# A change to a kernel

A Trainium2 kernel in raw Bass. Each change is traced through the code before it is run; then its result is given, and at the end why.

## The inputs

From the reference program:

~~~python
kernel_name = 'mk_perceiver_d2_seqx_r4_7ed8b7'
~~~

The reference program's inputs, by name, type and shape:

~~~text
x: float32 [16, 64, 256]
ctx_768: float32 [16, 1601, 192]
mask_BxS_bf1: bool [16, 64]
mask_BxS2_bf1: bool [16, 1601]
L0_xattn_Wq: float32 [256, 256]
L0_xattn_bq: float32 [256]
L0_xattn_Wk: float32 [192, 256]
L0_xattn_bk: float32 [256]
L0_xattn_Wv: float32 [192, 256]
L0_xattn_bv: float32 [256]
L0_xattn_Wo: float32 [256, 256]
L0_xattn_bo: float32 [256]
L0_attn_Wh: float32 [256, 256]
L0_attn_bh: float32 [256]
L0_attn_Wq: float32 [256, 256]
L0_attn_bq: float32 [256]
L0_attn_Wk: float32 [256, 256]
L0_attn_bk: float32 [256]
L0_attn_Wv: float32 [256, 256]
L0_attn_bv: float32 [256]
L0_attn_beta: float32 [256]
L0_attn_ln_w: float32 [256]
L0_attn_ln_b: float32 [256]
L0_attn_Wo: float32 [256, 256]
L0_attn_bo: float32 [256]
L0_ffn_gate_w: float32 [16, 256]
L0_ffn_w_gate: float32 [16, 256, 128]
L0_ffn_w_up: float32 [16, 256, 128]
L0_ffn_w_down: float32 [16, 128, 256]
L0_ffn_ws_gate: float32 [256, 128]
L0_ffn_ws_up: float32 [256, 128]
L0_ffn_ws_down: float32 [128, 256]
L1_xattn_Wq: float32 [256, 128]
L1_xattn_Wk: float32 [192, 128]
L1_xattn_Wv: float32 [192, 256]
L1_xattn_W_film_in: float32 [256, 512]
L1_xattn_b_film_in: float32 [512]
L1_xattn_W_film_out: float32 [256, 512]
L1_xattn_b_film_out: float32 [512]
L1_xattn_g_norm_in: float32 [256]
L1_xattn_b_norm_in: float32 [256]
L1_xattn_g_norm_out: float32 [256]
L1_xattn_b_norm_out: float32 [256]
L1_xattn_g_ffn: float32 [256]
L1_xattn_b_ffn: float32 [256]
L1_xattn_W1: float32 [256, 1024]
L1_xattn_b1: float32 [1024]
L1_xattn_W2: float32 [1024, 256]
L1_xattn_b2: float32 [256]
L1_xattn_log_dt: float32 [256]
L1_xattn_A_re: float32 [256, 64]
L1_xattn_A_im: float32 [256, 64]
L1_xattn_C_re: float32 [256, 64]
L1_xattn_C_im: float32 [256, 64]
L1_xattn_D_skip: float32 [256]
L1_xattn_mod_gate: float32 []
L1_attn_q_w: float32 [256, 256]
L1_attn_k_w: float32 [256, 256]
L1_attn_v_w: float32 [256, 256]
L1_attn_w1: float32 [32, 256]
L1_attn_w2: float32 [1024, 32]
L1_attn_conv_w: float32 [1024, 3]
L1_attn_bt_w: float32 [32, 256]
L1_attn_bt_b: float32 [32]
L1_attn_o_w: float32 [256, 512]
L1_attn_omega: float32 [1, 1, 1, 2]
L1_attn_phi: float32 [1, 1, 1, 2]
L1_ffn_gate_w: float32 [256, 8]
L1_ffn_w1: float32 [8, 256, 1024]
L1_ffn_w2: float32 [8, 1024, 256]
~~~

## The kernel

This version passes the check below. Parts that the changes do not touch are left out, as marked.

~~~python
from contextlib import ExitStack
import concourse.bass as bass
from concourse import mybir
ALU = mybir.AluOpType
ACT = mybir.ActivationFunctionType
AX = mybir.AxisListType
F32 = mybir.dt.float32
U32 = mybir.dt.uint32
U8 = mybir.dt.uint8
ds = bass.ds
P = 128
B, T, D = 16, 64, 256
TILES = B * T // P
KD = D // P
C, CH = 192, 96
NK = 1601
KC = -(-NK // P)
# ... lines 18 to 23 left out
class Core:
# ... lines 25 to 27 left out
        self.ident = ctx.enter_context(nc.sbuf_tensor("ident", [P, P], F32))
# ... lines 29 to 32 left out
        self.zero = ctx.enter_context(nc.sbuf_tensor("zero_column", [P, 1], F32))
# ... lines 34 to 37 left out
        for sem, value in waits:
# ... lines 39 to 41 left out
    def sem(self, name):
        return self.ctx.enter_context(self.nc.semaphore(name))
# ... lines 44 to 46 left out
            def sem(name):
                taken.append(stack.enter_context(self.nc.semaphore(name)))
                return taken[-1]
# ... lines 50 to 61 left out
    def __init__(self, sem, eng, base=0):
        self.sem, self.eng, self.base, self.n = sem, eng, base, 0
    def step(self, ins):
        ins.then_inc(self.sem, 1)
        self.n += 1
# ... lines 67 to 70 left out
    def link(self, ins):
        self.step(ins)
        self.wait()
class LayerNorm:
    def __init__(self, core, stack, name, transposed=True, source=None, affine=None):
        self.core, self.name = core, name
        self.source, self.affine = source or core.x, affine
        nc = core.nc
        sb = lambda n, s: stack.enter_context(nc.sbuf_tensor(f"{name}_ln_{n}", s, F32))
        self.stats = sb("stats", [P, TILES, 6])
        self.mv = sb("mean_var", [P, TILES, 2])
# ... lines 82 to 159 left out
def cross_attention(core):
    nc, ins, ps, flat = core.nc, core.ins, core.psum, core.flat
    DH, PAIRS = 16, 8
    with ExitStack() as stack:
        sb = lambda n, s: stack.enter_context(nc.sbuf_tensor(f"xa_{n}", s, F32))
        sem = lambda n: core.sem(f"xa_{n}")
# ... lines 166 to 171 left out
        pair_mask = sb("pair_mask", [P, 2])
# ... lines 173 to 176 left out
        prob = sb("prob", [P, 2, NK])
        probT = sb("probT", [P, KC, P])
# ... lines 179 to 182 left out
        oT = sb("oT", [P, 2, 2, T])
# ... lines 184 to 189 left out
        max_step, max_ready = sem("max_step"), sem("max_ready")
        e_lo, e_hi = sem("exp_lo"), sem("exp_hi")
        t_ps, t_act, t_dve = sem("probs_turned"), sem("probT_by_act"), sem("probT_by_dve")
        pv_done, sum_step, o_ready = sem("pv_done"), sem("sum_step"), sem("o_ready")
        o_turned, oT_ready, y_ps, x_done = sem("o_turned"), sem("oT_ready"), sem("y_in_psum"), sem("x_done")
# ... lines 195 to 387 left out
    nc, ins, ps = core.nc, core.ins, core.psum
    PAIRS = TILES // 2
    with ExitStack() as stack:
        sb = lambda n, s: stack.enter_context(nc.sbuf_tensor(f"la_{n}", s, F32))
        sem = lambda n: core.sem(f"la_{n}")
# ... lines 393 to 396 left out
        gain, bias = sb("gain", [P, D]), sb("bias", [P, D])
# ... lines 398 to 404 left out
        stats, mv, std = sb("stats", [P, 2, 6]), sb("mv", [P, 2, 2]), sb("std", [P, 2])
# ... lines 406 to 411 left out
        step, var_ready, std_ready, gated = sem("vector_step"), sem("var_ready"), sem("std_ready"), sem("gated")
        affine = sem("affine_step")
        turned, gT_ready, y_ps, x_done = sem("gated_turned"), sem("gT_ready"), sem("y_in_psum"), sem("x_done")
# ... lines 415 to 550 left out
def experts_top2(core):
    nc, ins, ps = core.nc, core.ins, core.psum
    E, M, SCALE = 16, 128, 2.5
    with ExitStack() as stack:
        sb = lambda n, s, t=F32: stack.enter_context(nc.sbuf_tensor(f"m2_{n}", s, t))
        sem = lambda n: core.sem(f"m2_{n}")
# ... lines 557 to 561 left out
        top, at = sb("top", [P, TILES, 8]), sb("at", [P, TILES, 8], U32)
# ... lines 563 to 571 left out
        r_ps, r_sb, step, made = sem("router_in_psum"), sem("scores_ready"), sem("route_step"), sem("index_made")
        gu_ps, silu_sb, hid_sb, y_ps, x_done = sem("gate_up_in_psum"), sem("silu_ready"), sem("hidden_ready"), sem("y_in_psum"), sem("x_done")
# ... lines 574 to 693 left out
        self.core = core
# ... lines 695 to 780 left out
        sb = lambda n, s: stack.enter_context(nc.sbuf_tensor(f"powers_{n}", s, F32))
# ... lines 782 to 813 left out
def topk_attention(core, xn, cT, ln):
    nc, ins, ps, flat = core.nc, core.ins, core.psum, core.flat
    H, DH, PAIRS, TOP = 4, 32, 2, 32
    MASKED, TAKEN = 1e30, -3e38
    with ExitStack() as stack:
        sb = lambda n, s, t=F32: stack.enter_context(nc.sbuf_tensor(f"tk_{n}", s, t))
        sem = lambda n: core.sem(f"tk_{n}")
# ... lines 821 to 827 left out
        s, left = sb("scores", [P, 2, NK]), sb("left", [P, 2, NK])
# ... lines 829 to 836 left out
        w_loaded, q_ps, q_sb, qw_ps, qw_sb = sem("weights_loaded"), sem("q_in_psum"), sem("q_ready"), sem("qw_in_psum"), sem("qw_ready")
        tm_ready, fold_ready, qwt_ready, mask_ready = sem("token_mask"), sem("fold_ready"), sem("qw_tile_ready"), sem("mask_ready")
        ctx_loaded = [sem(f"ctx_loaded{i}") for i in range(2)]
        s_ps, s_sb, step, picked, top_ready = sem("scores_in_psum"), sem("scores_ready"), sem("pick_step"), sem("picked"), sem("top_ready")
        c_done, e_done, a_ready, scale_ready = sem("cT_ready"), sem("exp_done"), sem("attn_ready"), sem("scale_ready")
        t_ps, t_sb, c_ps, cs_ready, f_ps, f_sb = sem("attn_turned"), sem("attnT_ready"), sem("c_in_psum"), sem("c_scaled"), sem("c_folded"), sem("folded_ready")
# ... lines 843 to 926 left out
            def weigh(i, h, g):
                n = 4 * i + 2 * h + g
                pe.wait_ge(a_ready, n + 1)
                pe.wait_ge(cs_ready, n)
                pe.wait_ge(f_sb, n)
                for c in (KC - 1, *range(KC - 1)):
                    mm = nc.tensor.transpose(flat[0:width(c), TCOL + c * P:TCOL + (c + 1) * P],
                                             e_all[:, c * P:c * P + width(c)], core.ident[:])
                    if c in (KC - 1, KC - 2):
                        mm.then_inc(t_ps, 1)
                pe.wait_ge(t_sb, 2 * n + 2)
                for c in range(KC):
                    mm = nc.tensor.matmul(flat[:, CCOL:CCOL + C], aT[0:width(c), c, :], ctx[0:width(c), h, c, :],
                                          start=(c == 0), stop=(c == KC - 1))
                mm.then_inc(c_ps, 1)
                pe.wait_ge(cs_ready, n + 1)
                for c in range(2):
                    mm = nc.tensor.matmul(ps[0:CH, 4, c * T:(c + 1) * T], cs[:, c * CH:(c + 1) * CH], fold[:],
                                          start=True, stop=True)
                mm.then_inc(f_ps, 1)
# ... lines 947 to 1031 left out
def filtered_ffn(core, xn, cT, kernel):
    nc, ins, ps = core.nc, core.ins, core.psum
    HID = 1024
    NT = TILES * P
    with ExitStack() as stack:
        sb = lambda n, s: stack.enter_context(nc.sbuf_tensor(f"ff_{n}", s, F32))
        sem = lambda n: core.sem(f"ff_{n}")
# ... lines 1039 to 1042 left out
        gain, bias = sb("gain", [P, D]), sb("bias", [P, D])
# ... lines 1044 to 1048 left out
        step, conv, y_ready = sem("step"), [sem(f"filtered{k}") for k in range(KD)], sem("y_ready")
        y_ps, xt_ready, h_ps, h_sb, f_ps, f_done, affine = sem("y_turned"), sem("xt_ready"), sem("hidden_in_psum"), sem("hidden_ready"), sem("ffn_in_psum"), sem("ffn_added"), sem("affine")
        with ExitStack() as inner:
# ... lines 1052 to 1054 left out
            def _(sp):
                for dst, n in ((params, "params"), (gate, None), (wv, "wv"), (wf, "film"), (film_bias, "film_bias"),
                               (w1, "w1"), (w2, "w2"), (b1, "b1"), (b2, "b2")):
                    src = ins["ff_" + n] if n else ins["ff_gate"].broadcast_to([P, 1])
# ... lines 1059 to 1100 left out
            def _(dve):
# ... lines 1102 to 1113 left out
                batch = lambda a, k: a[:, k, :].rearrange("p (b t) -> p b t", b=B)
# ... lines 1115 to 1146 left out
        with ExitStack() as inner:
# ... lines 1148 to 1173 left out
            def _(act):
                ln.scalar(act)
                g = 0
                for n in range(2):
                    for j in range(HID // P):
                        act.wait_ge(h_ps, g + 1)
                        nc.scalar.activation(hid[:, j, n * 512:(n + 1) * 512], ps[:, 4 + g % 4, :], ACT.Gelu,
                                             bias=b1[:, j:j + 1]).then_inc(h_sb, 1)
# ... lines 1182 to 1188 left out
        with ExitStack() as inner:
# ... lines 1190 to 1195 left out
            def _(dve):
# ... lines 1197 to 1201 left out
                c.link(nc.vector.tensor_tensor(ln.xn[:], ln.xn[:], wide(bias), ALU.add))
                c.link(nc.vector.tensor_tensor(core.x[:], core.x[:], ln.xn[:], ALU.add))
def filtered_cross_attention(core):
    nc = core.nc
    with ExitStack() as stack:
        ln = LayerNorm(core, stack, "tk")
        cT = stack.enter_context(nc.sbuf_tensor("cT", [CH, 2, TILES * P], F32))
        topk_attention(core, ln.xn, cT, ln)
        filtered_ffn(core, ln.xn, cT, core.filter.kernel)
def path_attention(core):
    nc, ins, ps, flat = core.nc, core.ins, core.psum, core.flat
    G, NT = 4, TILES * P
    LEVELS = (2, 4, 8, 16, 32)
    with ExitStack() as stack:
        sb = lambda n, s: stack.enter_context(nc.sbuf_tensor(f"pa_{n}", s, F32))
        sem = lambda n: core.sem(f"pa_{n}")
        w, wb, q, k = (sb(n, [P, G, NT]) for n in ("w", "wb", "q", "k"))
        v2 = sb("v2", [P, B, P])
        wo = sb("wo", [P, KD, 2, D])
        upper, mincl = sb("upper", [P, P]), sb("minus_upper_incl", [P, P])
        same = sb("same_block", [P, P])
# ... lines 1223 to 1228 stand in the diff
        with ExitStack() as inner:
            ln = LayerNorm(core, inner, "pa")
            isb = lambda n, s: inner.enter_context(nc.sbuf_tensor(f"pa_{n}", s, F32))
            w1, w2 = isb("w1", [P, KD, 32]), isb("w2", [32, 2, G, P])
            w32 = isb("w32", [32, NT])
# ... lines 1234 to 1240 left out
            step, p_ps, p_sb = sem("step"), sem("proj_in_psum"), sem("proj_ready")
            l_ps, l_sb, r_ps, r_sb = sem("low_in_psum"), sem("low_ready"), sem("raw_in_psum"), sem("raw_ready")
# ... lines 1243 to 1246 left out
            SLABS = [("k", k), ("q", q), ("beta", wb)]
            @block.sync
            def _(sp):
                for dst, n in ((w1, "w1"), (w2, "w2"), (conv, "conv"), (bb, "beta_bias"), (wv, "wv"), (wo, "wo")):
                    sp.dma_start(dst[:], ins["pa_" + n]).then_inc(w_loaded, 16)
# ... lines 1252 to 1256 left out
            def _(pool):
# ... lines 1258 to 1264 left out
                select(upper[:], [[1, P]], -1, -1, 0.0)
                select(mincl[:], [[1, P]], 0, -1, 0.0)
                select(first[:], [[-1, P]], -1, 1, 0.0)
                for h in range(2):
                    rows = slice(T * h, T * h + T)
                    select(below[rows, :], [[-1, T]], -1, 1, 0.0)
                    select(causal[rows, :], [[-1, T]], 0, 1, -1e30)
# ... lines 1272 to 1275 left out
                same_blocks(2, same[:])
                c.link(g.tensor_tensor(firstT[:], same[:], upper[:], ALU.mult))
                c.link(g.tensor_scalar(firstT[:], firstT[:], -1.0, None, ALU.mult))
                c.link(g.tensor_tensor(first[:], same[:], first[:], ALU.mult))
                c.link(g.tensor_scalar(first[:], first[:], -1.0, None, ALU.mult))
                for n, s in enumerate(LEVELS):
                    m = levelT[:, n, :]
                    same_blocks(2 * s, m)
# ... lines 1284 to 1289 stand in the diff
            def _(pe):
                ln.tensor(pe)
                pe.wait_ge(w_loaded, 6 * 16)
                for n in range(2):
                    pe.wait_ge(ln.xnT_ready, 2 * n + 2)
# ... lines 1295 to 1313 left out
                for g in range(G):
                    if g:
                        pe.wait_ge(r_sb, 4 * g)
                    for a in range(2):
                        for n in range(2):
                            nc.tensor.matmul(ps[:, 2 * a + n, :], w2[:, a, g, :], w32[:, n * 512:(n + 1) * 512],
                                             start=True, stop=True).then_inc(r_ps, 1)
# ... lines 1321 to 1326 left out
                pe.wait_ge(r_sb, 16)
# ... lines 1328 to 1338 left out
            def _(act):
                ln.scalar(act)
                for n in range(2):
                    act.wait_ge(l_ps, n + 1)
                    nc.scalar.activation(w32[:, n * 512:(n + 1) * 512], ps[0:32, 4 + n, :], ACT.Copy).then_inc(l_sb, 1)
                act.wait_ge(w_loaded, 6 * 16)
                m = 0
                for g in range(G):
                    for a in range(2):
                        for n in range(2):
                            act.wait_ge(r_ps, 4 * g + 2 * a + n + 1)
                            act.wait_ge(c_done, 2 * g)
                            nc.scalar.activation(raw[:, a, n * 512:(n + 1) * 512], ps[:, 2 * a + n, :],
                                                 ACT.Copy).then_inc(r_sb, 1)
                    for _ in range(3):
                        kind, dst = SLABS[m // G]
                        for n in range(2):
                            act.wait_ge(p_ps, 2 * m + n + 1)
                            o = dst[:, m % G, n * 512:(n + 1) * 512]
                            if kind == "beta":
                                nc.scalar.activation(o, ps[:, 6 + n, :], ACT.Sigmoid, bias=bb[:, m % G:m % G + 1]).then_inc(p_sb, 1)
                            else:
                                nc.scalar.activation(o, ps[:, 6 + n, :], ACT.Copy).then_inc(p_sb, 1)
                        m += 1
                    act.wait_ge(c_done, 2 * g + 2)
                    nc.scalar.activation(ab[:], ab[:], ACT.Silu, bias=core.zero[:]).then_inc(s_done, 1)
                    for n in range(2):
                        act.wait_ge(n_ps, 2 * g + n + 1)
                        nc.scalar.activation(ab[:, 0, n * 512:(n + 1) * 512], ps[:, 4 + n, :], ACT.Sqrt,
                                             bias=eps[:]).then_inc(n_sb, 1)
                for n in range(4):
                    act.wait_ge(v_ps, n + 1)
                    nc.scalar.activation(v2[:, 4 * n:4 * n + 4, :].rearrange("p b c -> p (b c)"), ps[:, n, :],
                                         ACT.Copy).then_inc(v_sb, 1)
            @block.vector
            def _(dve):
# ... lines 1375 to 1381 left out
                for g in range(G):
                    dve.wait_ge(r_sb, 4 * g + 4)
                    dve.wait_ge(n_used, g)
                    for a in range(2):
                        src, o = by(raw[:, a, :]), by(ab[:, a, :])
                        c.link(v.tensor_scalar(o, src, conv[:, a, g, 2:3], None, ALU.mult))
                        c.link(v.scalar_tensor_tensor(o[:, :, 1:T], src[:, :, 0:T - 1], conv[:, a, g, 1:2], o[:, :, 1:T],
                                                      ALU.mult, ALU.add))
                        v.scalar_tensor_tensor(o[:, :, 2:T], src[:, :, 0:T - 2], conv[:, a, g, 0:1], o[:, :, 2:T],
                                               ALU.mult, ALU.add).then_inc(c_done, 1)
                    dve.wait_ge(s_done, g + 1)
                    wide = lambda a: a.unsqueeze(1).broadcast_to([P, B, T])
# ... lines 1394 to 1396 left out
                    c.link(v.tensor_tensor(wg, wg, ab[:, 1, :], ALU.add))
                    v.tensor_tensor(ab[:, 1, :], wg, wg, ALU.mult).then_inc(sq_done, 1)
                    dve.wait_ge(n_sb, 2 * g + 2)
                    c.link(v.reciprocal(ab[:, 0, :], ab[:, 0, :]))
                    v.tensor_tensor(wg, wg, ab[:, 0, :], ALU.mult).then_inc(n_used, 1)
# ... lines 1402 to 1536 stand in the diff
                        for r in range(2):
                            mm = mmul(ps[:, t, 0:D], oT[:, c, r, t * P:(t + 1) * P],
                                      wo[:, c, r, :], start=(c + r == 0), stop=(c + r == 2))
# ... lines 1540 to 1613 stand in the diff
                                    ALU.add).then_inc(y_done, 1)
def expert_choice(core):
    nc, ins, ps = core.nc, core.ins, core.psum
    E, HID, CAP = 8, 1024, 16
    J, SLOTS = HID // P, B * CAP
    NT, PER = TILES * P, SLOTS // TILES
    with ExitStack() as stack:
        sb = lambda n, s, t=F32: stack.enter_context(nc.sbuf_tensor(f"ec_{n}", s, t))
        sem = lambda n: core.sem(f"ec_{n}")
# ... lines 1623 to 1628 left out
        top = sb("top", [E, B, 8])
# ... lines 1630 to 1638 left out
        made, g_ps, step, shifted, e_done, p_ready = (sem(n) for n in ("made", "scores_in_psum", "step", "shifted", "exp_done", "p_ready"))
        pt_ps, pt_sb, slot_ready, st_ps, hot_ready, weighted = (sem(n) for n in ("p_turned", "pT_ready", "slots_ready", "slots_turned", "hot_ready", "hot_weighted"))
        xin_ps, xin_sb, h_ps, h_sb, y_ps, y_sb = (sem(n) for n in ("xin_in_psum", "xin_ready", "hidden_in_psum", "hidden_ready", "y_in_psum", "y_ready"))
# ... lines 1642 to 1644 left out
        def _(sp):
            def load(e, s):
                sp.dma_start(w1[:, s], ins["ec_w1"][ds(e, 1)].rearrange("a p k n -> p (a k) n")).then_inc(e_loaded[s], 16)
                sp.dma_start(w2[:, s], ins["ec_w2"][ds(e, 1)].rearrange("a p j n -> p (a j) n")).then_inc(e_loaded[s], 16)
# ... lines 1649 to 1651 left out
            with sp.Fori(0, E // 2 - 1) as i:
                for s in range(2):
                    sp.wait_ge(y_ps, 2 * (2 * i + s) + 2)
# ... lines 1655 to 1665 left out
        def _(pe):
            mmul = nc.tensor.matmul
# ... lines 1668 to 1757 left out
        def _(dve):
# ... lines 1759 to 1762 left out
            logits = ps[:, 4, 0:TILES * E].rearrange("p (t e) -> p t e", e=E)
# ... lines 1764 to 1796 left out
        core = Core(nc, ctx, ins)
        start(core)
        core.filter = None
# ... lines 1800 to 1886 left out
def kernel(**inputs):
# ... lines 1888 to 1892 left out
    for name, a in laid_out({k: np.asarray(v) for k, v in inputs.items()}, np).items():
        a = np.ascontiguousarray(a)
        arrays[f"in_{name}"] = a
        ins[name] = nc.dram_tensor(f"in_{name}", a.shape, mybir.dt.from_np(a.dtype), kind="ExternalInput").ap()
# ... lines 1897 to 1901 left out
~~~

## The check

Each version is built for the chip and then run in the instruction-level simulator with its race detector on. The run must end, and the outputs must be finite and agree with the reference within bounds. A version can fail by a data race, a semaphore race, a deadlock, NaN or inf, wrong values, a read of memory that it has not written, or a refusal by the build. The simulator fills memory that was never written with NaN and refuses most reads of bytes that still belong to an earlier tile.

## Change 1, to the kernel above

~~~diff
--- before.py
+++ after.py
@@ -1223,6 +1223,8 @@
         levelT = sb("levelT", [P, len(LEVELS), P])
         first, firstT = sb("minus_first", [P, P]), sb("minus_firstT", [P, P])
         below, causal = sb("below", [P, T]), sb("causal", [P, T])
+        upper_c, first_c, firstT_c, ident_c = (sb(n, [P, T]) for n in
+            ("upper_compact", "minus_first_compact", "minus_firstT_compact", "ident_compact"))
         pair_mask = sb("pair_mask", [P, 2])
         masks, chained = sem("masks"), sem("mask_step")
         proj_done = sem("projected")
@@ -1284,6 +1286,11 @@
                     c.link(g.tensor_tensor(m, m, same[:], ALU.subtract))
                     c.link(g.tensor_tensor(same[:], m, same[:], ALU.add))
                     c.link(g.tensor_tensor(m, m, upper[:], ALU.mult))
+                c.link(g.tensor_tensor(mincl[:], mincl[:], same[:], ALU.mult))
+                for compact, full in ((upper_c, upper), (first_c, first), (firstT_c, firstT), (ident_c, core.ident)):
+                    for h in range(2):
+                        rows = slice(T * h, T * h + T)
+                        c.link(g.tensor_copy(compact[rows, :], full[rows, rows]))
                 same_blocks(16, blocks[:])
                 g.memset(same[:], 0.0).then_inc(masks, 1)
             @block.tensor
@@ -1402,135 +1409,197 @@
                 dve.wait_ge(p_sb, 24)
                 dve.wait_ge(n_used, G)
                 v.scalar_tensor_tensor(wb[:], wb[:], 2.0, w[:], ALU.mult, ALU.mult).then_inc(b_done, 1)
-        mt = sb("mt", [P, G, 4, P])
+        mt = sb("mt", [P, G, 4, T])
         cT = sb("cT", [P, 2, G, 4, P])
-        inv, invT, x = sb("inv", [P, G, 4, P]), sb("invT", [P, G, 4, P]), sb("x", [P, G, 4, P])
+        inv, invT, x = sb("inv", [P, G, 4, T]), sb("invT", [P, G, 4, T]), sb("x", [P, G, 4, T])
+        invT_bd, x_bd = sb("invT_bd", [P, G, 4, 2, T]), sb("x_bd", [P, G, 4, 2, T])
+        moving = sb("moving", [P, 4, G, T])
         wt, wbt, qt = (sb(n, [P, G, 2, T]) for n in ("wt", "wbt", "qt"))
         kt, vt = sb("kt", [P, G, T]), sb("vt", [P, P])
         rhs, sol = sb("rhs", [P, G, 4, T]), sb("sol", [P, G, 4, T])
+        y, z = sb("y", [P, G, 4, T]), sb("z", [P, G, 4, T])
         qwn = sb("qwn", [P, G, 4, P])
         prob = sb("prob", [P, 16, T])
         mx, den = sb("mx", [P, 16]), sb("den", [P, 16])
         probT = sb("probT", [P, 8, P])
         o = sb("o", [P, 16, 16])
         oT = sb("oT", [P, KD, 2, NT])
-        built, mt_ps, m_ps, mt_sb, m_sb, start_sb = (sem(n) for n in ("built", "mt_in_psum", "m_in_psum", "mt_ready", "m_ready", "start_ready"))
-        qw_ps, qw_sb, r_ps, r_sb = (sem(n) for n in ("qw_in_psum", "qw_ready", "rhs_in_psum", "rhs_ready"))
-        level_ready, x_ps, x_sb, t_ps, t_sb = (sem(n) for n in ("level_ready", "x_in_psum", "x_ready", "inv_in_psum", "inv_ready"))
-        sol_ps, sol_sb, log_ps, log_sb = (sem(n) for n in ("sol_in_psum", "sol_ready", "logits_in_psum", "logits_ready"))
-        sm_step, shifted, e_done, den_ready, pt_ps, pt_sb, o_ps, o_sb, ot_ps, ot_sb = (sem(n) for n in
-            ("softmax_step", "shifted", "exp_done", "den_ready", "prob_turned", "probT_ready", "o_in_psum", "o_ready", "o_turned", "oT_ready"))
-        y_ps, y_done, inv_step = sem("y_in_psum"), sem("y_done"), sem("inv_step")
+        zeroed, moving_ready, w_bd, qk_ready, vt_ready = (sem(n) for n in
+            ("zeroed", "moving_ready", "w_block_diagonal", "qk_ready", "vt_ready"))
+        m_ps, m_sb, inv_step, start_sb, bd_start = (sem(n) for n in
+            ("m_in_psum", "m_ready", "inv_step", "start_ready", "bd_start_ready"))
+        qr_ps, qr_sb, level_ready = sem("qw_rhs_in_psum"), sem("qw_rhs_ready"), sem("level_ready")
+        x_ps, x_sb, bd_by_act, t_ps, inv_sb, t_done = (sem(n) for n in
+            ("x_in_psum", "x_ready", "bd_by_act", "inv_in_psum", "inv_ready", "inv_update_done"))
+        first_ps, first_sb, z_ps, z_sb, w_ps, sol_sb = (sem(n) for n in
+            ("first_in_psum", "first_ready", "z_in_psum", "z_ready", "second_in_psum", "sol_ready"))
+        log_ps, log_sb, max_step, shifted, e_done, sum_step, den_ready = (sem(n) for n in
+            ("logits_in_psum", "logits_ready", "max_step", "shifted", "exp_done", "sum_step", "den_ready"))
+        pt_ps, pt_sb, o_ps, o_sb, ot_ps, ot_sb, y_ps, y_done = (sem(n) for n in
+            ("prob_turned", "probT_ready", "o_in_psum", "o_ready", "o_turned", "oT_ready", "y_in_psum", "y_done"))
         NL = len(LEVELS)
+        NI = NL - 1
+        half = (slice(0, T), slice(T, P))
         with ExitStack() as inner:
             block = inner.enter_context(nc.Block())
             four = lambda m: m.unsqueeze(1).broadcast_to([P, 4, m.shape[-1]])
             strip = lambda j: slice(32 * j, 32 * j + 32)
+            pairs = lambda m: m.rearrange("p (r c) -> p r c", r=2).unsqueeze(1).broadcast_to([P, 4, 2, T])
+            both = lambda m: m.unsqueeze(2).broadcast_to([P, 4, 2, T])
+            split = lambda m: m.rearrange("p j (r c) -> p j r c", r=2)
+            lo = lambda n: ps[:, n, 0:4 * T].rearrange("p (j c) -> p j c", j=4)
+            hi = lambda n: ps[:, n, 4 * T:8 * T].rearrange("p (j c) -> p j c", j=4)
             @block.gpsimd
             def _(pool):
                 g_ = nc.gpsimd
-                with pool.Fori(0, B) as b:
-                    pool.wait_ge(log_ps, G * b)
-                    pool.wait_ge(o_ps, b)
+                g_.memset(invT_bd[:], 0.0).then_inc(zeroed, 1)
+                g_.memset(x_bd[:], 0.0).then_inc(zeroed, 1)
+                def batch(b):
                     cols = ds(b * T, T)
-                    g_.tensor_copy(kt[:], k[:, :, cols]).then_inc(built, 1)
-                    for dst, src in ((wt, w), (wbt, wb), (qt, q)):
+                    pool.wait_ge(moving_ready, b + 1)
+                    for n, dst in enumerate((wt, wbt)):
                         for r in range(2):
-                            g_.tensor_tensor(dst[:, :, r, :], src[:, :, cols],
+                            g_.tensor_tensor(dst[:, :, r, :], moving[:, n],
                                              pair_mask[:, r:r + 1].unsqueeze(2).broadcast_to([P, G, T]), ALU.mult
-                                             ).then_inc(built, 1)
-                    g_.tensor_copy(vt[:], v2[:, ds(b, 1), :].rearrange("p a c -> p (a c)")).then_inc(built, 1)
+                                             ).then_inc(w_bd, 1)
                     for g in range(G):
-                        pool.wait_ge(m_sb, G * b + g + 1)
-                        g_.tensor_tensor(inv[:, g], inv[:, g], four(core.ident[:]), ALU.add).then_inc(start_sb, 1)
-                        pool.wait_ge(mt_sb, G * b + g + 1)
-                        g_.tensor_tensor(invT[:, g], mt[:, g], four(firstT[:]), ALU.mult).then_inc(inv_step, 1)
-                        g_.tensor_tensor(cT[:, 0, g], mt[:, g], four(levelT[:, 0, :]), ALU.mult).then_inc(level_ready, 1)
+                        pool.wait_ge(m_sb, 2 * (G * b + g + 1))
+                        g_.tensor_tensor(inv[:, g], inv[:, g], four(ident_c[:]), ALU.add)
+                        g_.tensor_tensor(invT[:, g], mt[:, g], four(firstT_c[:]), ALU.mult).then_inc(inv_step, 1)
+                        g_.tensor_tensor(split(cT[:, 0, g]), both(mt[:, g]), pairs(levelT[:, 0, :]), ALU.mult
+                                         ).then_inc(level_ready, 1)
                         pool.wait_ge(inv_step, G * b + g + 1)
-                        g_.tensor_tensor(invT[:, g], invT[:, g], four(core.ident[:]), ALU.add).then_inc(start_sb, 1)
+                        g_.tensor_tensor(invT[:, g], invT[:, g], four(ident_c[:]), ALU.add).then_inc(start_sb, 1)
                     for n in range(1, NL):
                         for g in range(G):
                             if n >= 2:
-                                pool.wait_ge(x_ps, G * (NL * b + n - 2) + g + 1)
-                            g_.tensor_tensor(cT[:, n % 2, g], mt[:, g], four(levelT[:, n, :]), ALU.mult).then_inc(level_ready, 1)
+                                pool.wait_ge(x_ps, G * (NI * b + n - 2) + g + 1)
+                            g_.tensor_tensor(split(cT[:, n % 2, g]), both(mt[:, g]), pairs(levelT[:, n, :]), ALU.mult
+                                             ).then_inc(level_ready, 1)
+                        if n == 1:
+                            for r in range(2):
+                                g_.tensor_tensor(qt[:, :, r, :], q[:, :, cols],
+                                                 pair_mask[:, r:r + 1].unsqueeze(2).broadcast_to([P, G, T]), ALU.mult
+                                                 ).then_inc(qk_ready, 1)
+                            g_.tensor_copy(kt[:], k[:, :, cols]).then_inc(qk_ready, 1)
+                    g_.tensor_copy(vt[:], v2[:, ds(b, 1), :].rearrange("p a c -> p (a c)")).then_inc(vt_ready, 1)
+                batch(0)
+                with pool.Fori(1, B) as b:
+                    batch(b)
             @block.tensor
             def _(pe):
                 mmul = nc.tensor.matmul
-                with pe.Fori(0, B) as b:
-                    pe.wait_ge(built, 8 * b + 8)
-                    pe.wait_ge(ot_sb, KD * b)
-                    def strips(bank, cols, left, right, done, free=None):
-                        for g in range(G):
-                            for j in range(4):
-                                if free and g == 0:
-                                    pe.wait_ge(free, G * b + j + 1)
-                                r = right[strip(j), g]
-                                mm = mmul(ps[:, bank + j, g * cols:(g + 1) * cols],
-                                          left[strip(j), g, :, :].rearrange("p a t -> p (a t)"), r, start=True, stop=True)
-                                if g == G - 1:
-                                    mm.then_inc(done, 1)
-                    strips(0, P, wt, wbt, mt_ps)
-                    strips(4, P, wbt, wt, m_ps)
-                    strips(0, P, wt, qt, qw_ps, mt_sb)
-                    strips(4, T, wbt, kt, r_ps, m_sb)
-                    for n in range(NL):
-                        last = n == NL - 1
-                        for g in range(G):
-                            pe.wait_ge(level_ready, G * (NL * b + n) + g + 1)
-                            if n == 0:
-                                pe.wait_ge(qw_sb, G * b + g + 1)
-                                pe.wait_ge(start_sb, 2 * (G * b + g + 1))
-                            else:
-                                pe.wait_ge(t_sb, (2 * NL - 1) * G * b + 2 * (G * (n - 1) + g + 1))
-                            for j in range(4):
-                                mm = mmul(ps[:, g, j * P:(j + 1) * P], cT[:, n % 2, g, j, :], inv[:, g, j, :],
-                                          start=True, stop=True)
-                            mm.then_inc(x_ps, 1)
-                        for g in range(G):
-                            c = 4 + 2 * (g % 2)
-                            pe.wait_ge(x_sb, G * (NL * b + n) + g + 1)
-                            if n == 0 and g < 2:
-                                pe.wait_ge(r_sb, G * b + G)
-                            elif g >= 2:
-                                pe.wait_ge(t_sb, (2 * NL - 1) * G * b + 2 * G * n + (g - 1) * (1 if last else 2))
-                            if not last:
-                                for j in range(4):
-                                    mm = mmul(ps[:, c, j * P:(j + 1) * P], invT[:, g, j, :], x[:, g, j, :], start=True, stop=True)
-                                mm.then_inc(t_ps, 1)
-                            for j in range(4):
-                                mm = mmul(ps[:, c + 1, j * P:(j + 1) * P], x[:, g, j, :], invT[:, g, j, :], start=True, stop=True)
-                            mm.then_inc(t_ps, 1)
-                    done = (2 * NL - 1) * G
+                def strips(at, left, right, done=None):
                     for g in range(G):
-                        pe.wait_ge(t_sb, done * b + 2 * G * (NL - 1) + g + 1)
                         for j in range(4):
-                            mm = mmul(ps[:, g, j * T:(j + 1) * T], invT[:, g, j, :],
-                                      rhs[:, g, j, :], start=True, stop=True)
-                        mm.then_inc(sol_ps, 1)
+                            mm = mmul(ps[:, j, at + g * T:at + (g + 1) * T],
+                                      left[strip(j), g, :, :].rearrange("p a t -> p (a t)"), moving[strip(j), right, g, :],
+                                      start=True, stop=True)
+                            if g == G - 1 and done:
+                                mm.then_inc(done, 1)
+                def logits(b):
+                    pe.wait_ge(qk_ready, 3 * b + 3)
+                    pe.wait_ge(sol_sb, G * b + G)
                     for g in range(G):
-                        pe.wait_ge(sol_sb, G * b + g + 1)
                         for j in range(4):
                             at = ps[:, 4 + g, j * T:(j + 1) * T]
                             mmul(at, qt[strip(g), j, :, :].rearrange("p a t -> p (a t)"), kt[strip(g), j, :], start=True, stop=False)
                             mm = mmul(at, qwn[:, g, j, :], sol[:, g, j, :], start=False, stop=True)
                         mm.then_inc(log_ps, 1)
+                def turn_probs(b):
                     pe.wait_ge(e_done, b + 1)
                     for c in range(8):
-                        mm = nc.tensor.transpose(ps[:, 2 + c // 4, (c % 4) * P:(c % 4 + 1) * P],
+                        mm = nc.tensor.transpose(ps[:, 6 + c // 4, (c % 4) * P:(c % 4 + 1) * P],
                                                  prob[:, 2 * c:2 * c + 2, :].rearrange("p a j -> p (a j)"), core.ident[:])
                         if c % 4 == 3:
                             mm.then_inc(pt_ps, 1)
+                def weigh(b):
+                    pe.wait_ge(pt_sb, 2 * b + 2)
+                    pe.wait_ge(vt_ready, b + 1)
                     for c in range(8):
-                        pe.wait_ge(pt_sb, 2 * b + c // 4 + 1)
                         for e in range(2):
-                            mm = mmul(ps[:, 4 * (1 - e), c * 16:(c + 1) * 16], probT[T * e:T * e + T, c, :],
+                            mm = mmul(ps[:, 6 + e, c * 16:(c + 1) * 16], probT[T * e:T * e + T, c, :],
                                       vt[T * e:T * e + T, c * 16:(c + 1) * 16], start=True, stop=True)
                     mm.then_inc(o_ps, 1)
+                def turn_out(b):
                     pe.wait_ge(o_sb, 2 * b + 2)
                     for c in range(KD):
-                        mm = nc.tensor.transpose(ps[:, 5, c * P:(c + 1) * P],
+                        mm = nc.tensor.transpose(ps[:, 6, c * P:(c + 1) * P],
                                                  o[:, 8 * c:8 * c + 8, :].rearrange("p a j -> p (a j)"), core.ident[:])
                     mm.then_inc(ot_ps, 1)
+                def batch(b, first):
+                    pe.wait_ge(moving_ready, b + 1)
+                    pe.wait_ge(w_bd, 4 * b + 4)
+                    strips(0, wt, 1)
+                    strips(4 * T, wbt, 0, m_ps)
+                    if not first:
+                        logits(b - 1)
+                    pe.wait_ge(m_sb, 2 * (G * b + G))
+                    strips(0, wt, 2)
+                    strips(4 * T, wbt, 3, qr_ps)
+                    for n in range(NI):
+                        for g in range(G):
+                            pe.wait_ge(level_ready, G * (NL * b + n) + g + 1)
+                            if n == 0:
+                                pe.wait_ge(qr_sb, 2 * (G * b + g + 1))
+                                pe.wait_ge(start_sb, G * b + g + 1)
+                            else:
+                                pe.wait_ge(inv_sb, (NI - 1) * G * b + G * (n - 1) + g + 1)
+                            for j in range(4):
+                                mm = mmul(ps[:, g, j * T:(j + 1) * T], cT[:, n % 2, g, j, :], inv[:, g, j, :],
+                                          start=True, stop=True)
+                            mm.then_inc(x_ps, 1)
+                        for g in range(G):
+                            c, s = 4 + g % 2, G * (NI * b + n) + g
+                            pe.wait_ge(x_sb, s + 1)
+                            pe.wait_ge(bd_by_act, s + 1)
+                            if n == 0:
+                                pe.wait_ge(bd_start, G * b + g + 1)
+                                if not first and g == 0:
+                                    pe.wait_ge(log_sb, G * b)
+                            if n or g >= 2:
+                                pe.wait_ge(t_done, s - 1)
+                            if n < NI - 1:
+                                for j in range(4):
+                                    mmul(ps[:, c, j * T:(j + 1) * T], invT_bd[:, g, j].rearrange("p a t -> p (a t)"),
+                                         x[:, g, j, :], start=True, stop=True)
+                            for j in range(4):
+                                mm = mmul(ps[:, c, (4 + j) * T:(5 + j) * T], x_bd[:, g, j].rearrange("p a t -> p (a t)"),
+                                          invT[:, g, j, :], start=True, stop=True)
+                            mm.then_inc(t_ps, 1)
+                        if not first:
+                            (turn_probs, weigh, turn_out, lambda _: None)[n](b - 1)
+                    for g in range(G):
+                        pe.wait_ge(t_done, G * (NI * b + NI - 1) + g + 1)
+                        for j in range(4):
+                            mm = mmul(ps[:, g, j * T:(j + 1) * T], invT_bd[:, g, j].rearrange("p a t -> p (a t)"),
+                                      rhs[:, g, j, :], start=True, stop=True)
+                        mm.then_inc(first_ps, 1)
+                    for g in range(G):
+                        pe.wait_ge(level_ready, G * (NL * b + NL - 1) + g + 1)
+                        pe.wait_ge(first_sb, G * b + g + 1)
+                        for j in range(4):
+                            mm = mmul(ps[:, g, (4 + j) * T:(5 + j) * T], cT[:, (NL - 1) % 2, g, j, :], y[:, g, j, :],
+                                      start=True, stop=True)
+                        mm.then_inc(z_ps, 1)
+                    if not first:
+                        pe.wait_ge(ot_sb, KD * b)
+                    for g in range(G):
+                        pe.wait_ge(z_sb, G * b + g + 1)
+                        if g >= 2:
+                            pe.wait_ge(sol_sb, G * b + g - 1)
+                        for j in range(4):
+                            mm = mmul(ps[:, 4 + g % 2, j * T:(j + 1) * T], invT_bd[:, g, j].rearrange("p a t -> p (a t)"),
+                                      z[:, g, j, :], start=True, stop=True)
+                        mm.then_inc(w_ps, 1)
+                pe.wait_ge(zeroed, 2)
+                batch(0, True)
+                with pe.Fori(1, B) as b:
+                    batch(b, False)
+                logits(B - 1)
+                turn_probs(B - 1)
+                weigh(B - 1)
+                turn_out(B - 1)
                 pe.wait_ge(ot_sb, KD * B)
                 for t in range(TILES):
                     for c in range(KD):
@@ -1540,74 +1609,125 @@
                     mm.then_inc(y_ps, 1)
             @block.scalar
             def _(act):
-                with act.Fori(0, B) as b:
-                    for n in range(NL):
-                        for g in range(G):
-                            m = G * (NL * b + n) + g
-                            act.wait_ge(x_ps, m + 1)
-                            if n:
-                                act.wait_ge(t_ps, (2 * NL - 1) * G * b + 2 * (G * (n - 1) + g + 1))
-                            nc.scalar.activation(x[:, g].rearrange("p j c -> p (j c)"), ps[:, g, :], ACT.Copy).then_inc(x_sb, 1)
-                    for g in range(G):
-                        act.wait_ge(sol_ps, G * b + g + 1)
-                        nc.scalar.activation(sol[:, g].rearrange("p j c -> p (j c)"),
-                                             ps[:, g, 0:4 * T], ACT.Copy).then_inc(sol_sb, 1)
+                a = nc.scalar
+                flatter = lambda m: m.rearrange("p j c -> p (j c)")
+                def move(b):
+                    for n, src in enumerate((w, wb, q, k)):
+                        mv = a.activation(moving[:, n], src[:, :, ds(b * T, T)], ACT.Copy)
+                    mv.then_inc(moving_ready, 1)
+                def exponentials(b):
                     act.wait_ge(shifted, b + 1)
-                    nc.scalar.activation(prob[:], prob[:], ACT.Exp, bias=core.zero[:]).then_inc(e_done, 1)
+                    a.activation(prob[:], prob[:], ACT.Exp, bias=core.zero[:]).then_inc(e_done, 1)
+                def probs_turned(b):
                     for c in range(2):
                         act.wait_ge(pt_ps, 2 * b + c + 1)
-                        nc.scalar.activation(probT[:, 4 * c:4 * c + 4, :].rearrange("p a j -> p (a j)"), ps[:, 2 + c, :],
-                                             ACT.Copy).then_inc(pt_sb, 1)
+                        a.activation(flatter(probT[:, 4 * c:4 * c + 4, :]), ps[:, 6 + c, :], ACT.Copy).then_inc(pt_sb, 1)
+                def out_turned(b):
                     act.wait_ge(ot_ps, b + 1)
                     for c in range(KD):
-                        nc.scalar.activation(oT[:, c, :, ds(b * T, T)],
-                                             ps[:, 5, c * P:(c + 1) * P].rearrange("p (r i) -> p r i", r=2),
-                                             ACT.Copy).then_inc(ot_sb, 1)
+                        a.activation(oT[:, c, :, ds(b * T, T)],
+                                     ps[:, 6, c * P:(c + 1) * P].rearrange("p (r i) -> p r i", r=2),
+                                     ACT.Copy).then_inc(ot_sb, 1)
+                def batch(b, first, last):
+                    for n in range(NI):
+                        for g in range(G):
+                            if n == 0:
+                                act.wait_ge(start_sb, G * b + g + 1)
+                            else:
+                                act.wait_ge(t_done, G * (NI * b + n - 1) + g + 1)
+                            a.activation(invT_bd[half[1], g, :, 1, :], invT[half[1], g], ACT.Copy).then_inc(bd_by_act, 1)
+                            act.wait_ge(x_ps, G * (NI * b + n) + g + 1)
+                            if n < NI - 1:
+                                a.activation(flatter(x[:, g]), ps[:, g, 0:4 * T], ACT.Copy)
+                            for r in range(2):
+                                mv = a.activation(x_bd[half[r], g, :, r, :], lo(g)[half[r]], ACT.Copy)
+                            mv.then_inc(x_sb, 1)
+                        if n == 1 and not last:
+                            act.wait_ge(qr_ps, G * b + G)
+                            move(b + 1)
+                        if not first and n < 2:
+                            (exponentials, probs_turned)[n](b - 1)
+                    if not first:
+                        out_turned(b - 1)
+                    for g in range(G):
+                        act.wait_ge(first_ps, G * b + g + 1)
+                        a.activation(flatter(y[:, g]), ps[:, g, 0:4 * T], ACT.Copy).then_inc(first_sb, 1)
+                    for g in range(G):
+                        act.wait_ge(z_ps, G * b + g + 1)
+                        a.activation(flatter(z[:, g]), ps[:, g, 4 * T:8 * T], ACT.Copy).then_inc(z_sb, 1)
+                move(0)
+                act.wait_ge(zeroed, 2)
+                batch(0, True, False)
+                with act.Fori(1, B - 1) as b:
+                    batch(b, False, False)
+                batch(B - 1, False, True)
+                exponentials(B - 1)
+                probs_turned(B - 1)
+                out_turned(B - 1)
             @block.vector
             def _(dve):
                 v = nc.vector
-                bank = lambda n: ps[:, n, :].rearrange("p (j c) -> p j c", j=4)
-                with dve.Fori(0, B) as b:
-                    for g in range(G):
-                        dve.wait_ge(mt_ps, G * b + g + 1)
-                        v.tensor_tensor(mt[:, g], bank(g), four(upper[:]), ALU.mult).then_inc(mt_sb, 1)
-                        dve.wait_ge(m_ps, G * b + g + 1)
-                        v.tensor_tensor(inv[:, g], bank(4 + g), four(first[:]), ALU.mult).then_inc(m_sb, 1)
-                    for g in range(G):
-                        dve.wait_ge(qw_ps, G * b + g + 1)
-                        v.tensor_tensor(qwn[:, g], bank(g), four(mincl[:]), ALU.mult).then_inc(qw_sb, 1)
-                        dve.wait_ge(r_ps, G * b + g + 1)
-                        v.tensor_tensor(rhs[:, g], ps[:, 4 + g, 0:4 * T].rearrange("p (j c) -> p j c", j=4), four(below[:]),
-                                        ALU.mult).then_inc(r_sb, 1)
-                    for n in range(NL):
-                        for g in range(G):
-                            c = 4 + 2 * (g % 2)
-                            at = (2 * NL - 1) * G * b + 2 * G * n
-                            if n < NL - 1:
-                                dve.wait_ge(t_ps, at + 2 * g + 1)
-                                v.tensor_tensor(inv[:, g], inv[:, g], bank(c), ALU.subtract).then_inc(t_sb, 1)
-                                dve.wait_ge(t_ps, at + 2 * g + 2)
-                            else:
-                                dve.wait_ge(t_ps, at + g + 1)
-                            v.tensor_tensor(invT[:, g], invT[:, g], bank(c + 1), ALU.subtract).then_inc(t_sb, 1)
-                    dve.wait_ge(pt_ps, 2 * b)
+                def log_out(b):
                     for g in range(G):
                         dve.wait_ge(log_ps, G * b + g + 1)
-                        v.scalar_tensor_tensor(prob[:, 4 * g:4 * g + 4, :], ps[:, 4 + g, 0:4 * T].rearrange("p (h j) -> p h j", h=4),
-                                               0.25, four(causal[:]), ALU.mult, ALU.add).then_inc(sm_step, 1)
-                    dve.wait_ge(sm_step, 6 * b + 4)
-                    v.tensor_reduce(mx[:], prob[:], AX.X, ALU.max).then_inc(sm_step, 1)
-                    dve.wait_ge(sm_step, 6 * b + 5)
+                        v.scalar_tensor_tensor(prob[:, 4 * g:4 * g + 4, :], lo(4 + g), 0.25, four(causal[:]),
+                                               ALU.mult, ALU.add).then_inc(log_sb, 1)
+                def shift(b):
+                    dve.wait_ge(log_sb, G * b + G)
+                    v.tensor_reduce(mx[:], prob[:], AX.X, ALU.max).then_inc(max_step, 1)
+                    dve.wait_ge(max_step, b + 1)
                     v.tensor_tensor(prob[:], prob[:], mx[:].unsqueeze(2).broadcast_to([P, 16, T]), ALU.subtract).then_inc(shifted, 1)
+                def sums(b):
                     dve.wait_ge(e_done, b + 1)
-                    v.tensor_reduce(den[:], prob[:], AX.X, ALU.add).then_inc(sm_step, 1)
-                    dve.wait_ge(sm_step, 6 * b + 6)
+                    v.tensor_reduce(den[:], prob[:], AX.X, ALU.add).then_inc(sum_step, 1)
+                    dve.wait_ge(sum_step, b + 1)
                     v.reciprocal(den[:], den[:]).then_inc(den_ready, 1)
+                def divide(b):
                     dve.wait_ge(den_ready, b + 1)
                     dve.wait_ge(o_ps, b + 1)
                     for e in range(2):
-                        v.tensor_tensor(o[:, e::2, :], ps[:, 4 * (1 - e), 0:P].rearrange("p (h c) -> p h c", h=8),
+                        v.tensor_tensor(o[:, e::2, :], ps[:, 6 + e, 0:P].rearrange("p (h c) -> p h c", h=8),
                                         den[:, e::2].unsqueeze(2).broadcast_to([P, 8, 16]), ALU.mult).then_inc(o_sb, 1)
+                def batch(b, first):
+                    for g in range(G):
+                        dve.wait_ge(m_ps, G * b + g + 1)
+                        v.tensor_tensor(mt[:, g], lo(g), four(upper_c[:]), ALU.mult).then_inc(m_sb, 1)
+                        v.tensor_tensor(inv[:, g], hi(g), four(first_c[:]), ALU.mult).then_inc(m_sb, 1)
+                    if not first:
+                        log_out(b - 1)
+                    for g in range(G):
+                        dve.wait_ge(qr_ps, G * b + g + 1)
+                        v.tensor_tensor(split(qwn[:, g]), both(lo(g)), pairs(mincl[:]), ALU.mult).then_inc(qr_sb, 1)
+                        v.tensor_tensor(rhs[:, g], hi(g), four(below[:]), ALU.mult).then_inc(qr_sb, 1)
+                    if not first:
+                        shift(b - 1)
+                    for g in range(G):
+                        dve.wait_ge(start_sb, G * b + g + 1)
+                        v.tensor_copy(invT_bd[half[0], g, :, 0, :], invT[half[0], g]).then_inc(bd_start, 1)
+                    for n in range(NI):
+                        for g in range(G):
+                            c = 4 + g % 2
+                            dve.wait_ge(t_ps, G * (NI * b + n) + g + 1)
+                            if n < NI - 1:
+                                v.tensor_tensor(inv[:, g], inv[:, g], lo(c), ALU.subtract).then_inc(inv_sb, 1)
+                                v.tensor_tensor(invT[:, g], invT[:, g], hi(c), ALU.subtract)
+                            else:
+                                v.tensor_tensor(invT_bd[half[1], g, :, 1, :], invT_bd[half[1], g, :, 1, :], hi(c)[half[1]],
+                                                ALU.subtract)
+                            v.tensor_tensor(invT_bd[half[0], g, :, 0, :], invT_bd[half[0], g, :, 0, :], hi(c)[half[0]],
+                                            ALU.subtract).then_inc(t_done, 1)
+                        if not first and n in (0, 2):
+                            (sums if n == 0 else divide)(b - 1)
+                    for g in range(G):
+                        dve.wait_ge(first_sb, G * b + g + 1)
+                        dve.wait_ge(w_ps, G * b + g + 1)
+                        v.tensor_tensor(sol[:, g], y[:, g], lo(4 + g % 2), ALU.subtract).then_inc(sol_sb, 1)
+                dve.wait_ge(zeroed, 2)
+                batch(0, True)
+                with dve.Fori(1, B) as b:
+                    batch(b, False)
+                for step in (log_out, shift, sums, divide):
+                    step(B - 1)
                 for t in range(TILES):
                     dve.wait_ge(y_ps, t + 1)
                     v.tensor_tensor(core.x[:, t, :], ps[:, t, 0:D], core.x[:, t, :],
~~~

### Trace

1. The hunks in order.
   - Masks: adds `upper_c`, `first_c`, `firstT_c`, `ident_c`, each [P, 64].
   - Mask build on Pool: multiplies `mincl` by `same`, then copies diagonal blocks into the four compacts.
   - Buffers: `mt`, `inv`, `invT`, `x` narrow to T columns; `invT_bd`, `x_bd`, `moving`, `y`, `z` are new; the semaphores are renamed.
   - Pool: memsets, then `batch(b)` builds `wt`, `wbt`, `inv`, `invT`, `cT`, `qt`, `kt`, `vt`.
   - PE: strips in banks 0-3, inverse updates in banks 4-5, and the previous batch's softmax tail in banks 4-7, interleaved with this batch.
   - ACT and DVE: matching evacuations, with batch b-1's tail inside batch b.

2. Masks. After the `LEVELS` loop `same` has become the block mask of size 64, so `mincl` is zero outside the diagonal blocks. Each `compact[rows, :]` takes `full[rows, rows]`, shape [64, 64], for h = 0 and 1, so all 128 rows are written. Each copy is linked, and the inner block ends before the second begins. Closed.

3. Space. Per partition, w, wb, q, k take 65536 bytes, `v2` 8192, `wo` 4096, and the printed masks and compacts about 6.5 KiB. The second phase is `mt` 4096, `cT` 16384, `inv`/`invT`/`x` 12288, the two `_bd` 16384, `moving` 4096, wt/wbt/qt 6144, kt 1024, vt 512, rhs/sol/y/z 16384, `qwn` 8192, prob and probT 8192, o 1024, oT 16384, mx and den 128: 111232 bytes. With `core.x` at 8192 and ident at 512 the printed sum is near 200 KiB, against the roughly 208 KiB the Trainium skill's SBUF page gives. Some `Core` allocations are left out, so the total cannot be completed; nothing printed exceeds the limit.

4. Shapes. `wt` carries two pair-masked copies, so `left` is [32, 128] against `moving[strip(j), right, g, :]` [32, 64]; rows (r, t) hold head r, as the compact form needs. `both(...)` and `pairs(...)` are [P, 4, 2, 64], three free dims. `invT_bd` has rows 0-63 in column block 0 and rows 64-127 in block 1, the rest memset to zero. Pool operands are all SBUF. The final correction `y - inv·(cT·y)` replaces the last level. Closed.

5. Banks 0-3. `strips` writes bank j from row strip j, so different row tiles use different banks. m results leave by DVE; PE waits `m_sb` 2*(4b+4) before the q/k strips. Level 0 waits `qr_sb` 2*(4b+g+1) before bank g. `first` waits `t_done`, z waits `first_sb`, and the next strips follow the `z_sb` waits. Closed.

6. Banks 4-5. Update s uses bank 4+g%2 and waits `t_done` ≥ s-1, which means update s-2 has been read. At b = 1, n = 0, g = 0 the wait `log_sb` ≥ 4 covers logits(0). The w matmul of g = 2 waits `sol_sb` ≥ 4b+1, so g = 0 is out. Banks 6-7 run logits, probs, weigh, out: `e_done` follows `log_sb`, then `pt_sb` 2b+2, `o_sb` 2b+2, and `ot_sb` 2b before the next batch's logits. Closed.

7. Deadlock in trip b = 1. PE after level 0 waits `e_done` ≥ 1. ACT runs `exponentials(0)` after its four level-0 evacuations and needs `shifted`, which DVE issues before `bd_start`. DVE `sums` follows its level-0 updates. `divide` sits after level 2 and needs `o_ps`, issued after level 1. `out_turned` follows level 3, with `ot_ps` issued after level 2. `move(b+1)` needs `qr_ps`, already passed by then. At the end, `batch(B - 1, False, True)` skips the move. No cycle.

8. Inverse state. DVE subtracts from `invT` with no increment, and the next DVE instruction increments `t_done`; the Trainium skill's PSUM page calls the VectorE queue strict FIFO. The next read of `invT` comes after `t_ps` of the next level, which PE raises after `bd_by_act`, which ACT raises after `t_done`. Pool's unmarked add to `inv` precedes its `start_sb` increment, and each core takes its shares in turn. `x` and `x_bd` are rewritten only after `t_done` of the previous level, or after `start_sb` at level 0. Closed.

9. `wt`, `wbt`, `moving`. ACT writes `moving` for b+1 after `qr_ps` 4b+4, which follows PE's strips, which follow `w_bd`. Pool rewrites `wt` after `moving_ready` b+2. Ordered.

10. `vt`. `weigh(b-1)` reads it in PE's batch b after level 1. Pool writes the new `vt` after waits up to `x_ps` at 4*(4b+2)+4, level 2 of batch b, which PE issues after `weigh(b-1)`. Ordered.

11. `qt` and `kt`. Readers: `logits(b - 1)`, in PE's batch b between `strips(4 * T, wbt, 0, m_ps)` and the `m_sb` wait. Writer: Pool's batch b, under `if n == 1:`, `g_.tensor_tensor(qt[:, :, r, :], q[:, :, cols], ...)` and `g_.tensor_copy(kt[:], k[:, :, cols])`. Does anything hold Pool until `logits(b-1)` has read them? At b = 1 Pool's waits before that point are `moving_ready` ≥ 2, `m_sb` ≥ 10, 12, 14, 16, and its own `inv_step` ≥ 5 to 8. The x_ps wait stands behind `if n >= 2:` and so comes later.

12. Tracing those waits back. `moving_ready` 2 follows `qr_ps` 4 of batch 0. `m_sb` 16 follows DVE's reads after `m_ps` 8, and PE raises `m_ps` 8 before it issues `logits(0)`. DVE's `log_out(0)`, which would wait `log_ps`, comes after the `m_sb` increments. So no chain from the logits(0) reads of `qt[strip(g), j, :, :]` and `kt[strip(g), j, :]` reaches Pool's write.

13. Could another engine supply the order? `qk_ready` goes from Pool to PE only. The removed Pool lines were `pool.wait_ge(log_ps, G * b)` and `pool.wait_ge(o_ps, b)`, the former ordering exactly this; no remaining Pool line waits on `log_ps` or anything after it before `qt`. Some twenty Pool instructions come first, so in timing the logits probably finish, but no semaphore makes it so. The same pair recurs for every b from 1 to 15.

14. Weighing. Banks, waits, shapes and the block algebra close. One fault remains: the write-after-read on `qt` and `kt` across batches, first at b = 1, which nothing orders. A detector that follows semaphore order would report it whatever the timing. The unsummed space is a lesser doubt. The forecast is a data race.

Verdict before the run: it fails with a data race (chance of passing: 20 in 100).

### Result

The version failed with a data race.

~~~text
RaceCondition: Single-core race (core 0)
WRITE(pa_qt) without proper synchronization with prior op READ(pa_qt) which is PE instruction #7057, but this WRITE is only synchronized with PE instructions through #7056.
Prior Instruction I-6310 :  PE Matmult wait:S[pa_sol_ready]>=R[PE_tmp_6307] out=[dt.float32@psum_set+2048:[[4096, 128], [1, 64]]] in=[dt.float32@pa_kt_set:[[256, 32], [1, 64]], dt.float32@pa_qt_set:[[512, 32], [1, 128]]] start_tensor_calc=True stop_tensor_calc=False tile_size=(32, 128) tile_position=(0, 0) 
Current Instruction I-5781 :  PL TensorTensor out=[dt.float32@pa_qt_set:[[512, 128], [128, 4], [1, 64]]] in=[dt.float32@pa_q_set:R[Pool_tmp_5786][[4096, 128], [1024, 4], [1, 64]], dt.float32@pa_pair_mask_set:[[2, 128], [0, 4], [0, 64]]] op=AluOpType.mult  update:S[pa_qk_ready]++1
~~~

## Trying a fix

Steps 11 to 13 found this fault: Pool's I-5781 writes `pa_qt` while ordered only through PE #7056, and #7057 is the first read in `logits`. The repair must put Pool's `qt` and `kt` writes behind all of `logits(b - 1)`, which raises `log_ps` to `G * b`.

~~~diff
--- before.py
+++ after.py
@@ -1478,4 +1478,5 @@
                                              ).then_inc(level_ready, 1)
                         if n == 1:
+                            pool.wait_ge(log_ps, G * b)
                             for r in range(2):
                                 g_.tensor_tensor(qt[:, :, r, :], q[:, :, cols],
~~~

The last increment of `logits(b - 1)` makes `log_ps` 4b, so both the `qt` and `kt` writes follow every read; at b = 0 the wait is for 0. No cycle arises: `logits(b - 1)` needs `qk_ready` 3b from the previous Pool batch, `sol_sb` 4b, and strips fed before the new wait. The later `log_ps` increments follow `qk_ready` 3b+3. A second fault in the later tail or wrong values could still be hidden, but the printed chains close. Chance of passing: 85 in 100.

The patched version passed the check.

The run confirms the cause and the wait, and showed no second fault; the patched version was not run on a chip. The patch cures the fault: `log_ps` comes from behind the last read in `logits`, and one wait covers `qt` and `kt`. At b = 0 it asks for 0 and holds nothing. Given up is the freedom of Pool to rebuild `qt` and `kt` beside those reads. What Pool does later in the batch, the `cT` builds from n = 2 on and the copy to `vt`, now stands behind the wait too.

## Why change 1 failed

The rule comes from the code: when one engine overwrites a single buffer that another engine reads, the overwrite must be ordered after those reads, and a semaphore that runs only from producer to consumer cannot supply that order. Before the change, `pool.wait_ge(log_ps, G * b)` stood ahead of all of Pool's building and protected both tiles.

The Trainium skill's architecture page calls unsynchronised access between independent engines a real hazard, so a chip could take wrong queries or keys. The many Pool instructions before the write make it timing dependent; not run.

The trace in hindsight. The forecast of a data race was right. Steps 11 and 12 found the pair and its missing order, and their counts 10, 12, 14, 16 and 5 to 8 recount correctly.

Step 8 is false at "The next read of `invT` comes after `t_ps` of the next level": ACT copies `invT` into `invT_bd` after `t_done`, and PE's matmul on `invT[:, g, j, :]` comes before its own `t_ps` increment. Below the last level, what follows `t_ps` is DVE's next update of `invT`, which reads and writes it.

The space sum of 111232 bytes recounts correctly; its total rested on left-out allocations. The patched version, with the same buffers, settles that doubt for the build, and the deadlock, bank and `vt` closures for the simulator only.

To carry over. When a consumer is moved into the next batch's iteration, trace every single-buffered operand it reads back from the producer's next overwrite, and check that some wait before that write follows the moved read, especially where the change deletes a producer's wait.
